# A change to a kernel

A Trainium2 kernel in Tile for eight cores. Each change is traced through the code before it is run; then its result is given, and at the end why.

## The inputs

From the reference program:

~~~python
kernel_name = 'mk_hybrid_d1_jaxref_r8_379b2b'
~~~

The reference program's inputs, by name, type and shape, before any split over the cores:

~~~text
L0_attn_a_x: bfloat16 [4, 512, 128]
L0_attn_a_Wq: bfloat16 [128, 128]
L0_attn_a_Wk: bfloat16 [128, 128]
L0_attn_a_Wv: bfloat16 [128, 128]
L0_attn_a_Wo: bfloat16 [128, 128]
L0_attn_a_bo: bfloat16 [128]
L0_attn_b_A: bfloat16 [256, 16]
L0_attn_b_Bm: bfloat16 [256, 16]
L0_attn_b_Cm: bfloat16 [16, 256]
L0_attn_b_Dv: bfloat16 [256]
L0_attn_b_W_dt: bfloat16 [256, 1]
L0_attn_b_conv_w: bfloat16 [256, 1, 3]
L0_attn_b_W_in: bfloat16 [512, 128]
L0_attn_b_W_out: bfloat16 [128, 256]
L0_ffn_Wg: bfloat16 [8, 128]
L0_ffn_bg: bfloat16 [8]
L0_ffn_bias: bfloat16 [8]
L0_ffn_W1: bfloat16 [8, 512, 128]
L0_ffn_b1: bfloat16 [8, 512]
L0_ffn_W2: bfloat16 [8, 128, 512]
L0_ffn_b2: bfloat16 [8, 128]
L0_ffn_Ws1: bfloat16 [512, 128]
L0_ffn_bs1: bfloat16 [512]
L0_ffn_Ws2: bfloat16 [128, 512]
L0_ffn_bs2: bfloat16 [128]
~~~

## The kernel

This version passes the check below. Parts that the changes do not touch are left out, as marked.

~~~python
import ml_dtypes
import numpy as np
from concourse import bass, mybir
from concourse.kernels.custom_comms.operand import DstId, remote_transfer
from concourse.libnrt import (
    PhysicalAddress,
    get_dma_mask_from_physical,
    logical_to_physical_core_id,
)
BF = mybir.dt.bfloat16
F32 = mybir.dt.float32
AF = mybir.ActivationFunctionType
OP = mybir.AluOpType
AX = mybir.AxisListType
EPS = 1e-5
THR = 1.0
K_ID, K_NEG, K_HM, K_DM, K_N = 0, 128, 256, 272, 288
C_I0, C_I1, C_COS1, C_SIN1, C_N1 = 0, 128, 256, 768, 1280
D_COS2, D_SIN2, D_SOB, D_SPA, D_SOA, D_SPB, D_SIG, D_N2 = 0, 384, 768, 770, 772, 774, 776, 784
SLOTS = ((3, 1), (0, 1), (2, 0), (3, 2), (1, 0))
def input_shard_spec():
    return {"L0_attn_a_x": (("core_a", "core_b"), None, None)}
# ... lines 23 to 36 left out
        def table(fn, slots):
            pos = np.concatenate([SLOTS[i][s] * 128 + np.arange(128, dtype=np.float32) for i in slots])
            return fn(pos[None, :] * inv[(np.arange(128) % 8) // 2][:, None])
# ... lines 40 to 55 left out
def send_arms(tc):
    for arm in tc.SwitchCoreId([mybir.EngineType.Pool], n=512):
        rank = arm.logical % 8
        base = arm.logical - rank
        def to(r, base=base, arm=arm):
            dst = logical_to_physical_core_id(base + r, arm.node_id_4, trn_type="TRN2")
            pa = PhysicalAddress.from_phys(dst)
            src = logical_to_physical_core_id(arm.logical, arm.node_id_4, trn_type="TRN2")
            mask = get_dma_mask_from_physical(src, dst)
            return DstId(rid=pa.rid, pnc=pa.pnc), [1 << b for b in range(16) if mask >> b & 1]
        yield rank, to
def kernel(tc, ins, outs):
# ... lines 68 to 70 left out
    P = lambda n: ins["L0_attn_a_" + n]
    S = lambda n: ins["L0_attn_b_" + n]
# ... lines 73 to 77 left out
    ydr = nc.dram_tensor("ydr", [4, 512, 128], BF)
    V, A, G, T, SP = nc.vector, nc.scalar, nc.gpsimd, nc.tensor, nc.sync
# ... lines 80 to 90 left out
    ):
        cnt = [0]
        def big():
            cnt[0] += 1
            return pbig.tile([128, 1024], F32, name=f"big{cnt[0]}", tag="big")
        turn, held = [0, 0], [False]
        def sm(j, dt=F32):
            cnt[0] += 1
            skip(j)
            k = 1 if held[0] and j == 0 else turn[j]
            return ((psa0, psa1), (psb0, psb1))[j][k].tile(
                [128, 512 if dt == F32 else 1024], dt, name=f"s{cnt[0]}", tag=f"s{j}{k}"
            )
        def skip(j):
            turn[j] = 1 - turn[j]
        def W(shape, dt, name):
            return wp.tile(shape, dt, name=name)
        def mm(o, l, r, st=True, sp=True):
            return T.matmul(o, lhsT=l, rhs=r, start=st, stop=sp, skip_group_check=True)
# ... lines 110 to 115 left out
        W2T = W([128, 4, 9, 128], BF, "W2T")
        WinT = W([128, 512], BF, "WinT")
        w0 = W([128, 9, 512], BF, "w0")
        WoutT = W([128, 2, 128], BF, "WoutT")
# ... lines 120 to 130 left out
        for a in range(3):
# ... lines 132 to 134 left out
            )
        SP.dma_start_transpose(out=WinT[:].unsqueeze(1), in_=S("W_in")[:, :])
        SP.dma_start_transpose(out=WoutT[:], in_=S("W_out")[:, :])
        SP.dma_start_transpose(out=CmT[:], in_=S("Cm")[:, :])
# ... lines 139 to 144 left out
        A.dma_start(out=c1[:], in_=kc1[bass.ds(s_ * 128, 128), :])
        A.preload_act_table(AF.Exp)
        A.dma_start(out=c2[:], in_=kc2[bass.ds(s_ * 128, 128), :])
        G.dma_start(out=kc[:], in_=kc0[:, :])
        boB = W([128, 128], BF, "boB")
        G.dma_start(out=boB[:], in_=P("bo")[:].partition_broadcast(128))
        Wgn = W([8, 128], BF, "Wgn")
        G.dma_start(out=Wgn[:], in_=Fi("Wg")[:, :])
        gb = W([8, 2], BF, "gb")
        G.dma_start(out=gb[:, 0:1], in_=Fi("bg")[:].unsqueeze(1))
        G.dma_start(out=gb[:, 1:2], in_=Fi("bias")[:].unsqueeze(1))
# ... lines 156 to 158 left out
        V.memset(wz[:], 0.0)
        warm = sm(1)
        def keep_warm(n, to=None):
            for _ in range(n):
                mm((to or warm)[:, 0:512], wz[:, 0:128], wz[:])
        keep_warm(9)
        b2z = W([128, 128], BF, "b2z")
        V.memset(b2z[:], 0.0)
# ... lines 167 to 170 left out
        QA = W([128, 16, 256], BF, "QA")
        QB = W([128, 16, 128], BF, "QB")
        KL = W([128, 256], BF, "KL")
        KH = W([128, 2, 256], BF, "KH")
# ... lines 175 to 178 left out
        A.copy(out=QA[0:64, 8:16, :], in_=wz[0:64, 0:256].unsqueeze(1).to_broadcast([64, 8, 256]))
        gram = sm(1)
        for i in range(2):
            mm(gram[:, i * 128 : (i + 1) * 128], wT[:, i, :], wT[:, i, :])
        gsq = W([128, 256], BF, "gsq")
        A.activation(out=gsq[:], in_=gram[:, 0:256], func=AF.Square)
        A.copy(out=QB[0:64, 8:16, :], in_=wz[0:64, 0:128].unsqueeze(1).to_broadcast([64, 8, 128]))
        ST = {}
        def stats_tile(e, tag, nb):
            st = ST[tag] = W([128, nb, 9], F32, f"st{tag}")
            e.memset(st[:], 0.0)
            e.memset(st[:, :, 8:9], 128 * EPS)
        for tag in ("a0", "a1"):
            stats_tile(V, tag, 2)
        def stats(src, nb, tag, between=None):
            st = ST[tag]
            mv = tp.tile([128, nb, 2], F32, name=f"mv{tag}", tag=f"mv{nb}")
            rs = tp.tile([128, nb], F32, name=f"rs{tag}", tag=f"rs{nb}")
            for j in range(nb):
                V.bn_stats(out=st[:, j, 0:6], in_=src[:, j, :])
            if between:
                between()
            for j in range(nb):
                V.bn_aggr(out=mv[:, j, :], in_=st[:, j, :])
            G.tensor_tensor(out=rs[:], in0=mv[:, :, 1], in1=mhalf[:, 0:nb], op=OP.pow)
            return mv, rs
        def normed(dst, src, mv, rs, j):
            return V.tensor_scalar(
                out=dst, in0=src, scalar1=mv[:, j, 0:1], scalar2=rs[:, j : j + 1], op0=OP.subtract, op1=OP.mult
            )
        ident = kc[:, K_ID : K_ID + 128]
        lo = stats(xb[:, 0:2, :], 2, "a0")
        hi = stats(xb[:, 2:4, :], 2, "a1")
        HM = W([128, 16, 128], BF, "HM")
        G.tensor_copy(out=HM[:], in_=kc[:, K_HM : K_HM + 16].unsqueeze(2).to_broadcast([128, 16, 128]))
        AB = W([128, 2, 2, 16], BF, "AB")
        G.dma_start(out=AB[:, 0], in_=S("A")[:, :].rearrange("(a p) n -> p a n", p=128))
        G.dma_start(out=AB[:, 1], in_=S("Bm")[:, :].rearrange("(a p) n -> p a n", p=128))
        Wdt = W([128, 2, 2], BF, "Wdt")
        G.dma_start(out=Wdt[:, 0, :], in_=S("W_dt")[:, :].rearrange("(a p) o -> p (a o)", p=128))
        xh = W([128, 4, 128], BF, "xh")
        def norm_in(*blocks):
            for b in blocks:
                normed(xh[:, b, :], xb[:, b, :], *(lo, hi)[b // 2], b % 2)
# ... lines 223 to 225 left out
        V.tensor_scalar(out=wR[:, :, :, 0], in0=wv[:, :, :, 1], scalar1=-1.0, scalar2=None, op0=OP.mult)
        V.tensor_copy(out=wR[:, :, :, 1], in_=wv[:, :, :, 0])
        norm_in(3, 2)
        wq, wk = wT[:, 0, :], wT[:, 1, :]
        wqr, wkr = (wR[:, i].rearrange("p i t -> p (i t)") for i in range(2))
        sg = W([128, 2], F32, "sg")
        V.tensor_copy(out=sg[:], in_=c2[:, D_SIG : D_SIG + 2])
        for i in range(2):
            V.tensor_copy(out=Va[:, 3 + i, :, 8:9], in_=sg[:, i : i + 1].unsqueeze(1).to_broadcast([128, 16, 1]))
        Fq = sm(1)
        for i in range(2):
            mm(Fq[:, i * 16 : (i + 1) * 16], gsq[:, i * 128 : (i + 1) * 128], kc[:, K_HM : K_HM + 16], i == 0, True)
# ... lines 238 to 243 left out
        xs1 = big()
        xs2 = sm(0)
        for i in (1, 0, 2, 3, 4):
            o = xs1[:, i * 128 : (i + 1) * 128] if i < 3 else xs2[:, (i - 3) * 128 : (i - 2) * 128]
# ... lines 248 to 253 left out
        )
        Ft = sm(1)
        mm(Ft[0:1, 0:32], ones[:], Fm[:].rearrange("p i h -> p (i h)"))
        xT1 = W([128, 384], BF, "xT1")
        xT2 = W([128, 256], BF, "xT2")
        A.copy(out=xT1[:], in_=xs1[:, 0:384])
        V.tensor_copy(out=xT2[:], in_=xs2[:, 0:256])
        V.tensor_copy(out=Fs[:], in_=Ft[0:1, 0:32])
# ... lines 262 to 264 left out
        V.tensor_scalar(out=ok[:], in0=ok[:], scalar1=THR, scalar2=None, op0=OP.is_le)
        V.tensor_reduce(out=safe[:], in_=ok[:], axis=AX.X, op=OP.min)
        qk1 = W([128, 512], BF, "qk1")
        q2 = W([128, 128], BF, "q2")
        pr1, pm1, pq2 = sm(1), big(), big()
        for pp, a, b in ((pr1, wqr, wkr), (pm1, wq, wk)):
            mm(pp[:, 0:256], a, xT1[:, 0:256])
            mm(pp[:, 256:512], b, xT1[:, 128:384])
        for o, a, b in ((0, wqr, wkr), (512, wq, wk)):
            mm(pq2[:, o : o + 128], a, xT2[:, 0:128])
            mm(pq2[:, o + 128 : o + 384], b, xT2[:, 0:256])
        vp = sm(0)
        for i, xv in enumerate((xT1[:, 128:256], xT1[:, 256:384], xT2[:, 0:128], xT2[:, 128:256])):
            mm(vp[:, i * 128 : (i + 1) * 128], xv, wT[:, 2, :])
# ... lines 279 to 281 left out
        A.copy(out=r1[0][:], in_=pr1[:])
        V.tensor_tensor(out=r1[1][:], in0=pm1[:, 0:512], in1=c1[:, C_COS1 : C_COS1 + 512], op=OP.mult)
# ... lines 284 to 287 left out
        V.tensor_tensor(out=r1[2][:], in0=r1[0][:], in1=c1[:, C_SIN1 : C_SIN1 + 512], op=OP.mult)
        V.tensor_tensor(out=qk1[:], in0=r1[1][:], in1=r1[2][:], op=OP.add)
        A.copy(out=r2[0][:], in_=pq2[:, 0:384])
        A.copy(out=r2[1][:], in_=pq2[:, 512:896])
        G.tensor_copy(out=KH[:, 0, :], in_=qk1[:, 256:512])
        G.dma_start(out=Wdt[:, 1, :], in_=S("Dv")[:].rearrange("(a p) -> p a", p=128))
        cwB = W([128, 256, 3], BF, "cwB")
        G.dma_start(
            out=cwB[:].rearrange("p e k -> p (e k)"),
            in_=S("conv_w")[:, :, :].rearrange("e o k -> (e o k)").partition_broadcast(128),
        )
        DvB = W([128, 256], BF, "DvB")
        G.dma_start(out=DvB[:], in_=S("Dv")[:].partition_broadcast(128))
        Winn = W([128, 2, 128], BF, "Winn")
        G.dma_start(out=Winn[:], in_=S("W_in")[256:512, :].rearrange("(a p) d -> p a d", p=128))
        def rope2():
            V.tensor_tensor(out=r2[2][:], in0=r2[0][:], in1=c2[:, D_SIN2 : D_SIN2 + 384], op=OP.mult)
            V.tensor_tensor(out=r2[3][:], in0=r2[1][:], in1=c2[:, D_COS2 : D_COS2 + 384], op=OP.mult)
            V.tensor_tensor(out=q2[:], in0=r2[2][:, 0:128], in1=r2[3][:, 0:128], op=OP.add)
            V.tensor_tensor(out=KL[0:64, :], in0=r2[2][0:64, 128:384], in1=r2[3][0:64, 128:384], op=OP.add)
            V.tensor_tensor(out=KH[64:128, 1, :], in0=r2[2][64:128, 128:384], in1=r2[3][64:128, 128:384], op=OP.add)
        def half(h0):
            return slice(0, 64) if h0 < 8 else slice(64, 128)
        def maskA(h0, n):
            r = half(h0)
            V.tensor_tensor(
                out=QA[r, h0 : h0 + n, :].rearrange("p h (b c) -> p h b c", b=2),
                in0=qk1[r, 0:256].rearrange("p (b c) -> p b c", b=2).unsqueeze(1).to_broadcast([64, n, 2, 128]),
                in1=HM[r, h0 : h0 + n, :].unsqueeze(2).to_broadcast([64, n, 2, 128]),
                op=OP.mult,
            )
        def maskB(h0, n):
            r = half(h0)
            V.tensor_tensor(
                out=QB[r, h0 : h0 + n, :], in0=q2[r, :].unsqueeze(1).to_broadcast([64, n, 128]),
                in1=HM[r, h0 : h0 + n, :], op=OP.mult,
            )
# ... lines 325 to 330 left out
        def softexp(sp, name):
            pT = pp_.tile([128, 8, 128], BF, name=name, tag="pT")
            n = 8 // len(sp)
            for i, t in enumerate(sp):
                A.activation(
                    out=pT[:, i * n : (i + 1) * n, :].rearrange("p u c -> p (u c)"), in_=t[:], func=AF.Exp, scale=0.125
                )
            return pT
        def score_tiles(i):
            return [sm(1), sm(1)] if i % 3 == 2 else [big()]
        def unit(sp, u):
            n = 8 // len(sp)
            return sp[u // n][:, u % n * 128 : (u % n + 1) * 128]
        def scoresA(g, mid):
            sp = score_tiles(g)
            for i in range(4):
                if i == 2:
                    mid()
                h = 4 * g + i
                kk = keys[h // 8]
                mm(unit(sp, 2 * i), kk[K_A], QA[:, h, 128:256], True, False)
                mm(unit(sp, 2 * i), ident, neg, False, True)
                mm(unit(sp, 2 * i + 1), kk[K_O2], QA[:, h, 0:128])
            return sp
        def valuesA(g, pT):
            for i in range(4):
                h = 4 * g + i
                mm(oA[:, :, h, :], pT[:, 2 * i + 1, :], Va[:, 3:5, h, :], g == 0 and i == 0, False)
                mm(oA[:, 0, h, :], pT[:, 2 * i, :], Va[:, 0, h, :], False, True)
        keysB = (K_A, K_B, K_O1)
        def scoresB(g, mid):
            sp = score_tiles(4 + g)
            for i in range(8):
                if i == 4:
                    mid()
                h, k = divmod(8 * g + i, 3)
                mm(unit(sp, i), keys[h // 8][keysB[k]], QB[:, h, :], True, k != 1)
                if k == 1:
                    mm(unit(sp, i), ident, neg, False, True)
            return sp
        def valuesB(g, pT):
            for i in range(8):
                h, k = divmod(8 * g + i, 3)
                mm(oB[:, h, :], pT[:, i, :], Va[:, k, h, :], False, k == 2)
# ... lines 375 to 379 left out
        def gate_weights():
            V.tensor_copy(out=gc[:], in_=Wgn[:, 0:1])
            V.tensor_scalar(out=Wg2[:], in0=Wgn[:], scalar1=gc[:], scalar2=None, op0=OP.subtract)
            V.tensor_tensor(out=Wg2[:, 0:1], in0=gb[:, 0:1], in1=gb[:, 1:2], op=OP.add)
        def gate_weights_T():
            pt = sm(0, BF)
            T.transpose(out=pt[:, 0:8], in_=Wg2[:], identity=ident[0:8, 0:8])
            V.tensor_copy(out=WgT[:], in_=pt[:, 0:8])
        A.copy(out=Va[:, 0, :, 0:8], in_=vh(0))
        for i in range(2):
            A.activation(out=Va[:, 3 + i, :, 0:8], in_=vh(1), func=AF.Copy, scale=sg[:, i : i + 1])
        A.copy(out=Va[:, 1:3, :, 0:8], in_=vp[:, 256:512].rearrange("p (b h d) -> p b h d", b=2, h=16))
        def true_max():
            MA = W([128, 256], BF, "MA")
            MB = W([128, 512], BF, "MB")
# ... lines 395 to 398 left out
            maskB(8, 8)
            pt = sm(1, BF)
            T.transpose(out=pt[:, 0:128], in_=neg, identity=ident)
            V.memset(MB[:], 0.0)
            V.tensor_copy(out=MA[:, 0:128], in_=pt[:, 0:128])
            V.tensor_copy(out=MB[:, 256:384], in_=pt[:, 0:128])
            for o, c in ((MA, 1), (MB, 0)):
                V.tensor_scalar(
                    out=o[:, 128:256], in0=sg[:, c : c + 1].to_broadcast([128, 128]), scalar1=-80000.0, scalar2=None,
                    op0=OP.mult,
                )
# ... lines 410 to 419 left out
            for g in range(8):
# ... lines 421 to 428 left out
                )
            V.tensor_scalar(out=mx[:, 2, :], in0=mx[:, 0, :], scalar1=sg[:, 0:1], scalar2=None, op0=OP.mult)
            V.scalar_tensor_tensor(
                out=mx[:, 2, :], in0=mx[:, 1, :], scalar=sg[:, 1:2], in1=mx[:, 2, :], op0=OP.mult, op1=OP.add
            )
            MT = W([128, 3, 128], BF, "MT")
            V.memset(MT[:], 0.0)
            for c, h in ((64, 0), (0, 8)):
                V.tensor_scalar(out=MT[:, :, c : c + 8], in0=mx[:, :, h : h + 8], scalar1=-1.0, scalar2=None, op0=OP.mult)
                V.scalar_tensor_tensor(
                    out=MT[:, :, c + 8 : c + 16], in0=mx[:, :, h : h + 8], scalar=-1.0, in1=MT[:, :, c : c + 8],
                    op0=OP.mult, op1=OP.subtract,
                )
            pt = sm(1, BF)
            for i in range(3):
                T.transpose(out=pt[:, i * 128 : (i + 1) * 128], in_=MT[:, i, :], identity=ident)
# ... lines 445 to 467 left out
        ov = psa0.tile([128, 512], F32, name="ov", tag="s00")
# ... lines 469 to 475 left out
        def frames():
            tags = ("f00", "f01", "s0", "s1", "f10", "f11")
            st = W([128, 6, 9], F32, "stn")
            G.memset(st[:], 0.0)
            G.memset(st[:, :, 8:9], 128 * EPS)
            for i, tag in enumerate(tags):
                ST[tag] = st[:, i : i + 1, :]
            for f in range(2):
                for j in range(2):
                    G.memset(xt[f][j][:, 0:1], 1.0)
                    G.memset(wr[f][j][:], 0.0)
                    G.memset(wr[f][j][:, 8:9], 1.0)
        def post_attn(j):
            rec = tp.tile([128, 16, 1], F32, name=f"rec{j}", tag="rec")
            at = tp.tile([128, 128], BF, name=f"at{j}", tag="at")
            if j == 0:
                o = oA[:, 0]
            else:
                tot = W([128, 16, 9], F32, "tot")
                V.tensor_tensor(out=tot[:], in0=oB, in1=obs[:], op=OP.add)
                o = tot[:]
            V.reciprocal(out=rec[:], in_=o[:, :, 8:9])
            V.tensor_tensor(
                out=at[:].rearrange("p (h d) -> p h d", h=16), in0=o[:, :, 0:8], in1=rec[:].to_broadcast([128, 16, 8]),
                op=OP.mult,
            )
            if j == 0:
                V.tensor_copy(out=obs[:], in_=oA[:, 1])
            yield
            pt = sm(j, BF)
            T.transpose(out=pt[:, 0:128], in_=at[:], identity=ident)
            atT = tp.tile([128, 128], BF, name=f"atT{j}", tag="atT")
            V.tensor_copy(out=atT[:], in_=pt[:, 0:128])
            yield
            po = sm(j)
            b0, b1 = SLOTS[3 if j else 1]
            mm(po[:, 0:128], c1[:, C_I0 : C_I0 + 128], xb[:, b0, :], True, False)
            mm(po[:, 0:128], c1[:, C_I1 : C_I1 + 128], xb[:, b1, :], False, False)
            mm(po[:, 0:128], atT[:], wT[:, 3, :], False, True)
            V.tensor_tensor(out=x1[:, j, :], in0=po[:, 0:128], in1=boB[:], op=OP.add)
        class FFN:
            def __init__(self, f, j, xin, xout):
                self.f, self.j, self.xin, self.xout = f, j, xin, xout
                self.tag = f"{f}{j}"
                self.hs, self.hb, self.po = {}, {}, {}
                self.side = []
            def norm(self):
                f, j = self.f, self.j
                mv, rs = stats(self.xin[:, j : j + 1, :], 1, "f" + self.tag)
                yield
                normed(xt[f][j][:, 1:128], self.xin[:, j, 1:128], mv, rs, 0)
                yield
                pt = sm(j, BF)
                T.transpose(out=pt[:, 0:128], in_=xt[f][j][:], identity=ident)
                self.xT = W([128, 128], BF, f"xT{self.tag}")
                V.tensor_copy(out=self.xT[:], in_=pt[:, 0:128])
            def logits(self):
                j = self.j
                lg = sm(j)
                mm(lg[:, 0:8], self.xT[:], WgT[:])
                self.ls = tp.tile([128, 8], F32, name=f"ls{self.tag}", tag="ls")
                self.m8 = tp.tile([128, 8], F32, name=f"m8{self.tag}", tag="m8")
                V.tensor_copy(out=self.ls[:], in_=lg[:, 0:8])
                V.max(out=self.m8[:], in_=self.ls[:])
            def gates_a(self):
                self.th = th = tp.tile([128, 8], F32, name=f"th{self.tag}", tag="th")
                A.activation(out=th[:], in_=self.ls[:], func=AF.Tanh, scale=0.5)
            def gates_parts(self):
                f, j, th = self.f, self.j, self.th
                self.wf = W([128, 8], F32, f"wf{self.tag}")
                self.sum = W([128, 128], F32, f"acc{self.tag}")
                V.tensor_scalar(out=th[:], in0=th[:], scalar1=0.5, scalar2=0.5, op0=OP.mult, op1=OP.add)
                yield
                V.scalar_tensor_tensor(
                    out=self.wf[:], in0=self.ls[:], scalar=self.m8[:, 1:2], in1=th[:], op0=OP.is_ge, op1=OP.mult
                )
                yield
                V.tensor_copy(out=wr[f][j][:, 0:8], in_=self.wf[:])
            def gates(self):
                for _ in self.gates_parts():
                    pass
            def gates_T(self):
                f, j = self.f, self.j
                pw = sm(1 - j, BF)
                T.transpose(out=pw[:, 0:128], in_=wr[f][j][:], identity=ident)
                self.wrT = W([128, 128], BF, f"wrT{self.tag}")
                V.tensor_copy(out=self.wrT[:], in_=pw[:, 0:128])
            def up(self, g):
                self.up_mm(g)
                self.up_act(g)
            def up_mm(self, g, lo=0, hi=8):
                hb = self.hb[g] = big()
                for i, (e, t) in enumerate(groups[g]):
                    if lo <= i < hi:
                        mm(hb[:, i * 128 : (i + 1) * 128], W1p[:, e, t * 128 : (t + 1) * 128], self.xT[:])
            def up_act(self, g, lo=0, hi=8):
                hi, hb = min(hi, len(groups[g])), self.hb[g]
                if lo == 0:
                    self.ht = hp.tile([128, 8, 128], BF, name=f"h{self.tag}{g}", tag="h")
                ht = self.ht
                A.activation(
                    out=ht[:, lo:hi, :].rearrange("p i c -> p (i c)"), in_=hb[:, lo * 128 : hi * 128], func=AF.Gelu
                )
                for i in range(lo, hi):
                    self.hs[groups[g][i]] = ht[:, i, :]
            def mm(self, g, swap=False, apart=False, only=None):
                if g not in self.po:
                    po = sm(self.j ^ swap)
                    self.po[g] = [po[:, 0:128], (big() if apart else po)[:, 128:256]]
                es = [e for e, t in groups[g] if t == 3]
                for i, e in enumerate(es):
                    for t in range(4) if only in (None, i) else ():
                        mm(self.po[g][i], self.hs[e, t], W2T[:, t, e, :], t == 0 and (apart or not i), t == 3 and e != 8)
            def last(self):
                po = self.po[4][0]
                mm(po, self.wrT[:], b2z[:], False, not self.side)
                for s in self.side:
                    mm(po, ident, s[:], False, s is self.side[-1])
            def acc_side(self, g, only=None):
                po = self.po[g]
                for i, e in enumerate([e for e, t in groups[g] if t == 3]):
                    if only not in (None, i):
                        continue
                    s = W([128, 128], BF, f"sd{self.tag}{e}")
                    A.activation(
                        out=s[:], in_=po[i], func=AF.Copy, scale=self.wf[:, e : e + 1]
                    )
                    self.side.append(s)
            def acc(self, g, only=None):
                j, po = self.j, self.po[g]
                for i, e in enumerate([e for e, t in groups[g] if t == 3]):
                    if only not in (None, i):
                        continue
                    o, w = po[i], self.wf[:, e : e + 1] if e < 8 else None
                    if e == 8:
                        V.tensor_tensor(out=self.xout[:, j, :], in0=o, in1=self.sum[:], op=OP.add)
                    elif e == 1 and j == 0:
                        self.odd = W([128, 128], F32, f"odd{self.tag}")
                        V.tensor_scalar(out=self.odd[:], in0=o, scalar1=w, scalar2=None, op0=OP.mult)
                    else:
                        s = self.odd if e % 2 and j == 0 else self.sum
                        V.scalar_tensor_tensor(
                            out=s[:], in0=o, scalar=w, in1=s[:] if e else self.xin[:, j, :], op0=OP.mult, op1=OP.add
                        )
            def fold(self):
                V.tensor_tensor(out=self.sum[:], in0=self.sum[:], in1=self.odd[:], op=OP.add)
        x2 = W([128, 2, 128], F32, "x2")
        x3 = W([128, 2, 128], F32, "x3")
        x4 = W([128, 2, 128], BF, "x4")
        f1 = [FFN(0, j, x1, x2) for j in range(2)]
        f2 = [FFN(1, j, x3, x4) for j in range(2)]
        def weights1():
            for a in range(9):
                V.tensor_tensor(out=W1p[:, a, :], in0=W1T[:, a, :], in1=w0[:, a, :], op=OP.subtract)
                if a in (1, 4, 6, 7):
                    b = {1: 0, 4: 2, 6: 5, 7: 7}[a]
                    G.dma_start(
                        out=W1p[0:1, b : a + 1, :].rearrange("p e h -> p (e h)"),
                        in_=Fi("b1")[b : a + 1, :].rearrange("e h -> (e h)").unsqueeze(0),
                    )
                elif a == 8:
                    G.dma_start(out=W1p[0:1, 8, :], in_=Fi("bs1")[:].unsqueeze(0))
                yield
        def chain(*gens):
            for g in gens:
                if callable(g):
                    g()
                    yield
                else:
                    yield from g
                    yield
        Wc = W([128, 4, 256], BF, "Wc")
        WoH = W([128, 2, 128], BF, "WoH")
        wm = W([128, 1], F32, "wm")
        Wa = W([128, 128], BF, "Wa")
        Wgm = W([128, 128], BF, "Wgm")
        M1 = W([128, 128], BF, "M1")
        CmO = W([96, 128], BF, "CmO")
        CmR = W([128, 2, 96], BF, "CmR")
        zt = W([128, 2, 128], BF, "zt")
        zT = W([128, 2, 130], BF, "zT")
        stt = W([96, 2, 128], F32, "stt")
        mt = [W([96, 128], BF, f"mt{j}") for j in range(2)]
        EDG = [W([128, 128], BF, f"edg{j}") for j in range(2)]
        SPt = [W([96, 4], F32, f"spt{j}") for j in range(2)]
        su = [W([96, 128], F32, f"su{j}") for j in range(2)]
        ini = W([96, 2], F32, "ini")
        car = W([96, 1], F32, "car")
        wmR = W([128, 128], BF, "wmR")
        def weights2():
            WdR = W([128, 2, 128], BF, "WdR")
            WdB = W([128, 2, 16], BF, "WdB")
            DvW = W([128, 2, 128], BF, "DvW")
            G.tensor_copy(out=WdR[:], in_=Wdt[:, 0, :].unsqueeze(2).to_broadcast([128, 2, 128]))
            G.tensor_tensor(
                out=WdB[:], in0=AB[:, 1, :, :], in1=Wdt[:, 0, :].unsqueeze(2).to_broadcast([128, 2, 16]), op=OP.mult
            )
            yield
            G.tensor_tensor(
                out=DvW[:], in0=Winn[:], in1=Wdt[:, 1, :].unsqueeze(2).to_broadcast([128, 2, 128]), op=OP.mult
            )
            G.memset(Wa[:], 0.0)
            G.memset(Wgm[:], 0.0)
            G.memset(CmR[:], 0.0)
            G.tensor_copy(
                out=CmR[:].rearrange("p a (k n) -> p a k n", k=3)[:, :, :, 0:16],
                in_=CmT[:].unsqueeze(2).to_broadcast([128, 2, 3, 16]),
            )
            G.memset(zT[:], 0.0)
            yield
            V.tensor_reduce(out=wm[:], in_=WinT[:, 256:512], axis=AX.X, op=OP.add)
            V.tensor_scalar(out=wm[:], in0=wm[:], scalar1=1.0 / 256, scalar2=None, op0=OP.mult)
            yield
            pw = sm(0)
            for a in range(2):
                mm(pw[:, 0:16], WdR[:, a, :], AB[:, 0, a, :], a == 0, a == 1)
            for a in range(2):
                mm(pw[:, 16:32], Winn[:, a, :], WdB[:, a, :], False, a == 1)
            for a in range(2):
                mm(pw[:, 128:256], DvW[:, a, :], WoutT[:, a, :], False, a == 1)
            for a in range(2):
                mm(pw[0:96, 256:384], CmR[:, a, :], WoutT[:, a, :], False, a == 1)
            yield
            V.tensor_copy(out=Wgm[:, 0:16], in_=pw[:, 16:32])
            V.tensor_scalar(
                out=Wa[:, 0:96].rearrange("p (k n) -> p k n", k=3)[:, :, 0:16],
                in0=pw[:, 0:16].unsqueeze(1).to_broadcast([128, 3, 16]), scalar1=wm[:], scalar2=None, op0=OP.mult,
            )
            yield
            A.copy(out=M1[:], in_=pw[:, 128:256])
            A.copy(out=CmO[:], in_=pw[0:96, 256:384])
            yield
            for j in range(2):
                G.memset(EDG[j][:], 0.0)
                G.memset(SPt[j][:], 0.0)
                G.memset(su[j][:], 0.0)
            G.memset(SPt[0][0:16, 1:2], 1.0)
            G.memset(SPt[1][0:64, 0:1], 1.0)
            G.memset(car[:], 1.0)
            G.memset(ini[:], 0.0)
            for r in (32, 64):
                G.memset(ini[r : r + 16, 1:2], 1.0)
                G.tensor_copy(out=ini[r : r + 16, 0:1], in_=sg[r : r + 16, 0:1])
            G.tensor_copy(out=wmR[:], in_=wm[:].to_broadcast([128, 128]))
            for k in range(3):
                G.tensor_tensor(out=Wc[:, k, :], in0=WinT[:, 0:256], in1=cwB[:, :, k], op=OP.mult)
            G.tensor_tensor(out=Wc[:, 3, :], in0=WinT[:, 256:512], in1=DvB[:], op=OP.mult)
            G.tensor_tensor(out=Wc[:, 1, :], in0=Wc[:, 1, :], in1=Wc[:, 3, :], op=OP.subtract)
            for r in (32, 64):
                G.tensor_copy(out=CmZ[r : r + 16, 0, :], in_=CmZ[0:16, 0, :])
            G.tensor_scalar(out=CmZ[:, 1, :], in0=CmZ[:, 0, :], scalar1=-1.0, scalar2=None, op0=OP.mult)
            G.tensor_scalar(out=WoH[:], in0=WoutT[:], scalar1=0.5, scalar2=None, op0=OP.mult)
        steps = [("A", g) for g in range(4)] + [("B", g) for g in range(6)]
        scores = lambda t, mid: (scoresA if t[0] == "A" else scoresB)(t[1], mid)
        side = chain(post_attn(0), f1[0].norm())
        wgen = weights1()
        def late_loads():
            yield
            yield
            G.dma_start(out=b2z[0:8, :], in_=Fi("b2")[:, :])
            G.dma_start(out=b2z[8:9, :], in_=Fi("bs2")[:].unsqueeze(0))
            G.dma_start(out=CmZ[0:16, 0, :], in_=S("Cm")[:, :])
        lw = late_loads()
        w2 = weights2()
        vals = lambda t, p: (valuesA if t[0] == "A" else valuesB)(t[1], p)
        prev = None
        for i, (blk, g) in enumerate(steps):
            if i == 0:
                sps.append(scores(steps[1], no))
            pT = softexp(sps[i], f"pT{i}")
            def mid():
                if i == 4:
                    gate_weights_T()
                if i in (5, 6):
                    next(side)
            if prev:
                vals(*prev)
            if i == 4:
                next(side)
            if i + 2 < len(steps):
                sps.append(scores(steps[i + 2], mid))
            if i == 1:
                frames()
            if i == 3:
                gate_weights()
            prev = ((blk, g), pT)
            if i == 6:
                next(side)
            for _ in range({3: 2, 4: 2, 5: 1, 6: 2}.get(i, 0)):
                next(wgen, None)
            next(lw, None)
            if i in (2, 4):
                next(w2, None)
            if i == 8:
                keep_warm(4, sm(0))
            if i == 9:
                for _ in side:
                    pass
                a_ = f1[0]
        held[0] = False
        A.preload_act_table(AF.Gelu)
        vals(*prev)
        a_.up(0)
        for _ in wgen:
            pass
        zc = [zT[:, j, 1:129] for j in range(2)]
        def ssm_pre(j, ap=None, between=None):
            mv, rs = stats(x2[:, j : j + 1, :], 1, f"s{j}", between)
            yield
            normed(zt[:, j, :], x2[:, j, :], mv, rs, 0)
            yield
            pt = sm(j, BF)
            T.transpose(out=pt[:, 0:128], in_=zt[:, j, :], identity=ident)
            V.tensor_copy(out=zc[j], in_=pt[:, 0:128])
            yield
            ap = (ap or sm)(j)
            mm(ap[:, 0:128], Wa[:], zc[j])
            mm(ap[:, 128:256], wmR[:], zc[j])
            mm(ap[:, 256:384], Wgm[:], zc[j])
            dts = tp.tile([16, 128], F32, name=f"dts{j}", tag="dts")
            A.copy(out=dts[:], in_=ap[0:16, 128:256])
            yield
            V.tensor_tensor(out=su[j][0:16, :], in0=ap[0:16, 256:384], in1=dts[:], op=OP.mult)
            yield
            V.tensor_tensor_scan(
                out=stt[:, j, :], data0=ap[0:96, 0:128], data1=su[j][:], initial=ini[:, j : j + 1], op0=OP.mult, op1=OP.add
            )
        def exchange(cc, j):
            for rank, to in send_arms(tc):
                d, e = to(rank ^ 1)
                me, f = to(rank)
                par = rank & 1
                sem = cc.sems[j].sem
                tr = [
                    remote_transfer(dst_ids=[d], dma_engine_mask=e[i], remote_sem=sem, src=src, dst=dst)
                    for i, (src, dst) in enumerate(
                        [(zt[0:1, j, :], EDG[j][0:1, :]), (zt[127:128, j, :], EDG[j][1:2, :])]
                    )
                ]
                so = 2 * par if j == 0 else 1 - par
                for i, t in enumerate((d, me)[: 2 - j]):
                    m = [q for q in (e, f)[i] if q > e[1]][4 * i : 4 * i + 4]
                    for k, r in enumerate((32, 0)):
                        c = so + k * (1 - j)
                        o = 64 if j and k else 32
                        tr.append(
                            remote_transfer(
                                dst_ids=[t], dma_engine_mask=sum(m[2 * k : 2 * k + 2]), remote_sem=sem,
                                src=stt[r : r + 16, j, 127:128], dst=SPt[j][o : o + 16, c : c + 1],
                            )
                        )
                cc.remote_dma_fused(tr)
            cc.wait_inc(cc.sems[j], 10 - 4 * j, acquire=[EDG[j][:], SPt[j][:]])
        def carries():
            V.tensor_scalar(out=mt[0][:], in0=stt[:, 0, :], scalar1=SPt[0][:, 1:2], scalar2=None, op0=OP.mult)
            yield
            c = [SPt[0][32:48, k : k + 1] for k in range(4)]
            V.scalar_tensor_tensor(out=car[32:48, :], in0=c[1], scalar=c[2], in1=c[3], op0=OP.mult, op1=OP.add)
            yield
            V.tensor_scalar(
                out=mt[1][:], in0=stt[:, 1, :], scalar1=car[:], scalar2=SPt[1][:, 0:1], op0=OP.mult, op1=OP.mult
            )
        def ssm_main(j, D):
            y = sm(0)[:, 0:256]
            for e in range(2):
                es = slice(e * 128, (e + 1) * 128)
                mm(y[:, es], Wc[:, 3, es], zc[j], e == 0, False)
                mm(D[:, es], Wc[:, 0, es], zT[:, j, 0:128], e == 0, False)
                mm(D[:, es], Wc[:, 1, es], zc[j], False, False)
                mm(D[:, es], Wc[:, 2, es], zT[:, j, 2:130], False, False)
            return y
        def ssm_states(j, k, t):
            for e in range(2):
                es = slice(e * 128, (e + 1) * 128)
                mm(t[:, es], CmZ[:, k, es], mt[j][:], False, not k)
        def ssm_post(j, y, D):
            po = sm(j)
            hp_, o = po[:, 128:130], po[:, 0:128]
            def halos():
                so, sp_ = (D_SOB, D_SPA) if j == 0 else (D_SOA, D_SPB)
                mm(hp_, zt[:, 1 - j, :], c2[:, so : so + 2], False, False)
                mm(hp_, EDG[j][:], c2[:, sp_ : sp_ + 2], False, True)
            def copy():
                hl = tp.tile([128, 2], BF, name=f"hl{j}", tag="hl")
                V.tensor_copy(out=hl[:], in_=hp_)
                return hl
            mm(o, zc[j], ident, True, False)
            mm(o, zc[j], M1[:], False, False)
            if j:
                yield
                halos()
                hl = copy()
            ssm_states(j, 0, y)
            th = tp.tile([128, 256], F32, name=f"tg{j}", tag="tg")
            A.activation(out=th[:], in_=y, func=AF.Tanh, scale=0.5)
            t = tp.tile([128, 256], BF, name=f"tz{j}", tag="tz")
            if j:
                yield
            ssm_states(j, 1, D)
            yield
            if not j:
                mm(o, mt[0][:], CmO[:], False, False)
                halos()
                hl = copy()
                yield
            for e in range(2):
                es = slice(e * 128, (e + 1) * 128)
                mm(D[:, e * 128 : e * 128 + 1], Wc[:, 0, es], hl[:, 0:1], False, False)
                mm(D[:, e * 128 + 127 : e * 128 + 128], Wc[:, 2, es], hl[:, 1:2], False, e == 1)
            V.scalar_tensor_tensor(out=t[:], in0=th[:], scalar=1.0, in1=D, op0=OP.add, op1=OP.mult)
            yield
            if j:
                mm(o, mt[1][:], CmO[:], False, False)
            yield
            for e in range(2):
                mm(o, t[:, e * 128 : (e + 1) * 128], WoH[:, e, :], False, e == 1)
            V.tensor_tensor(out=x3[:, j, :], in0=o, in1=x2[:, j, :], op=OP.add)
        def run(gen):
            for _ in gen:
                pass
        SP.dma_start(
            out=ydr[:, :, :].rearrange("b (p c) d -> p b (c d)", p=128),
            in_=W1p[:, 8, :].unsqueeze(1).to_broadcast([128, 4, 512]),
        )
        a_, b_ = f1
        side = chain(post_attn(1), f1[1].norm())
        next(side)
        next(w2)
        a_.up(1)
        a_.logits()
        a_.gates_a()
        next(w2)
        next(side)
        next(w2)
        next(side)
        next(w2)
        next(side)
        a_.gates()
        a_.up(2)
        a_.up(3)
        a_.mm(0)
        a_.mm(1)
        a_.up(4)
        next(side)
        a_.acc(0, 0)
        next(side)
        a_.acc(0, 1)
        a_.mm(2, True)
        a_.acc(1)
        b_.up(0)
        b_.logits()
        a_.acc(2)
        b_.up_mm(1)
        b_.gates_a()
        b_.up_act(1)
        skip(1)
        a_.gates_T()
        a_.mm(3)
        a_.mm(4)
        a_.last()
        b_.up(2)
        bg = b_.gates_parts()
        a_.acc(3)
        next(bg)
        a_.fold()
        next(bg)
        a_.acc(4)
        run(bg)
        run(w2)
        shared = [EDG[0][:], EDG[1][:], SPt[0][:], SPt[1][:], ydr[:, :, :]]
        with tc.collective(replica_groups=[list(range(8))], shared_outs=shared, sems=4) as cc:
            wide = []
            def wide_ap(j):
                wide.append(big())
                return wide[0]
            side = ssm_pre(0, wide_ap)
            next(side)
            b_.up(3)
            b_.mm(0)
            b_.acc(0)
            b_.up(4)
            b_.mm(1)
            b_.acc_side(1)
            next(side)
            b_.gates_T()
            b_.mm(2, True)
            b_.acc_side(2)
            b_.mm(3, apart=True, only=0)
            next(side)
            b_.mm(3, only=1)
            b_.acc(3)
            b_.mm(4)
            next(side)
            b_.last()
            next(side)
            b_.acc(4)
            run(side)
            exchange(cc, 0)
            sB = ssm_pre(1)
            next(sB)
            wb = big()
            DA = wb[:, 512:768]
            yA = ssm_main(0, DA)
            keep_warm(5, wb)
            cg = carries()
            next(cg)
            post = ssm_post(0, yA, DA)
            next(post)
            next(sB)
            next(cg)
            next(post)
            next(sB)
            next(post)
            next(sB)
            next(post)
            next(sB)
            run(post)
            n0 = f2[0].norm()
            next(n0)
            run(sB)
            exchange(cc, 1)
            next(n0)
            a_, b_ = f2
            DB = sm(1)[:, 0:256]
            yB = ssm_main(1, DB)
            keep_warm(3, big())
            post = ssm_post(1, yB, DB)
            next(post)
            run(cg)
            run(n0)
            next(post)
            a_.up_mm(0)
            next(post)
            def send(j):
                for rank, to in send_arms(tc):
                    d, e = to(0)
                    b, s = divmod(rank, 2)
                    blk = 3 - s if j else s
                    cc.remote_dma_fused(
                        [
                            remote_transfer(
                                dst_ids=[d], dma_engine_mask=sum(e[:8]), remote_sem=cc.sems[2 + j].sem,
                                src=x4[:, j, :], dst=ydr[b, blk * 128 : blk * 128 + 128, :],
                            )
                        ]
                    )
                    if rank == 0:
                        cc.wait_inc(cc.sems[2 + j], 64, acquire=[ydr[:, :, :]])
                SP.dma_start(out=out[:, j * 256 : j * 256 + 256, :], in_=ydr[:, j * 256 : j * 256 + 256, :])
            next(post)
            a_.up_act(0)
            a_.up(1)
            next(post)
            run(post)
            a_.logits()
            n1 = b_.norm()
            next(n1)
            a_.gates_a()
            a_.up(2)
            a_.gates()
            a_.mm(0)
            a_.up(3)
            next(n1)
            a_.mm(1)
            run(n1)
            a_.up(4)
            a_.mm(2, True, only=0)
            b_.up(0)
            a_.mm(2, only=1)
            a_.acc(0)
            a_.acc(1)
            b_.logits()
            b_.up_mm(1)
            b_.up_act(1)
            b_.gates_a()
            a_.mm(3)
            a_.acc(2)
            skip(1)
            a_.gates_T()
            b_.up(2)
            a_.mm(4)
            a_.last()
            bg = b_.gates_parts()
            a_.acc(3)
            next(bg)
            a_.fold()
            next(bg)
            a_.acc(4)
            send(0)
            run(bg)
            b_.up(3)
            b_.mm(0)
            b_.acc(0)
            b_.up(4)
            b_.gates_T()
            b_.mm(1)
            b_.acc_side(1)
            b_.mm(2, True)
            b_.acc_side(2)
            b_.mm(3, apart=True)
            b_.acc(3)
            b_.mm(4, True)
            b_.last()
            b_.acc(4)
            send(1)
~~~

## The check

Each version is built for the chip and then run in the instruction-level simulator with its race detector on. The run must end, and the outputs must be finite and agree with the reference within bounds. A version can fail by a data race, a semaphore race, a deadlock, NaN or inf, wrong values, a read of memory that it has not written, or a refusal by the build. The simulator fills memory that was never written with NaN and refuses most reads of bytes that still belong to an earlier tile. Tile gives a tile its slot at its first write; tiles of one tag take their slots in the order in which the code first writes them, while other ready work may be reordered; a deadlock over slots is found when the kernel is built. The race detector takes semaphore waits and drains, with what follows from them, as order. Queue order serves between TensorE's matmuls and transposes, except in the row-tile case below; on another engine it does not order a compute instruction's write after an earlier compute instruction's read, whatever the distance. It also counts as data races, when nothing orders them, two engines on one PSUM bank and 32-partition quadrant, reads included; two matmuls from different row tiles of one tiling mode into one bank and quadrant; and two Pool instructions in which different Q7 cores both read or both write the same 16 partitions, the cores being counted from each operand's start partition. A wait on an engine's compute instruction covers its earlier compute instructions. Most reads of SBUF or PSUM bytes last written under another tensor's name are refused, padding included.

## Change 1, to the kernel above

~~~diff
--- before.py
+++ after.py
@@ -683,28 +683,6 @@
             )
             G.memset(zT[:], 0.0)
             yield
-            V.tensor_reduce(out=wm[:], in_=WinT[:, 256:512], axis=AX.X, op=OP.add)
-            V.tensor_scalar(out=wm[:], in0=wm[:], scalar1=1.0 / 256, scalar2=None, op0=OP.mult)
-            yield
-            pw = sm(0)
-            for a in range(2):
-                mm(pw[:, 0:16], WdR[:, a, :], AB[:, 0, a, :], a == 0, a == 1)
-            for a in range(2):
-                mm(pw[:, 16:32], Winn[:, a, :], WdB[:, a, :], False, a == 1)
-            for a in range(2):
-                mm(pw[:, 128:256], DvW[:, a, :], WoutT[:, a, :], False, a == 1)
-            for a in range(2):
-                mm(pw[0:96, 256:384], CmR[:, a, :], WoutT[:, a, :], False, a == 1)
-            yield
-            V.tensor_copy(out=Wgm[:, 0:16], in_=pw[:, 16:32])
-            V.tensor_scalar(
-                out=Wa[:, 0:96].rearrange("p (k n) -> p k n", k=3)[:, :, 0:16],
-                in0=pw[:, 0:16].unsqueeze(1).to_broadcast([128, 3, 16]), scalar1=wm[:], scalar2=None, op0=OP.mult,
-            )
-            yield
-            A.copy(out=M1[:], in_=pw[:, 128:256])
-            A.copy(out=CmO[:], in_=pw[0:96, 256:384])
-            yield
             for j in range(2):
                 G.memset(EDG[j][:], 0.0)
                 G.memset(SPt[j][:], 0.0)
@@ -716,15 +694,41 @@
             for r in (32, 64):
                 G.memset(ini[r : r + 16, 1:2], 1.0)
                 G.tensor_copy(out=ini[r : r + 16, 0:1], in_=sg[r : r + 16, 0:1])
+            yield
+            V.tensor_reduce(out=wm[:], in_=WinT[:, 256:512], axis=AX.X, op=OP.add)
+            V.tensor_scalar(out=wm[:], in0=wm[:], scalar1=1.0 / 256, scalar2=None, op0=OP.mult)
+            yield
+            pw = sm(0)
+            for a in range(2):
+                mm(pw[:, 0:16], WdR[:, a, :], AB[:, 0, a, :], a == 0, a == 1)
+            for a in range(2):
+                mm(pw[:, 16:32], Winn[:, a, :], WdB[:, a, :], False, a == 1)
+            for a in range(2):
+                mm(pw[:, 128:256], DvW[:, a, :], WoutT[:, a, :], False, a == 1)
+            for a in range(2):
+                mm(pw[0:96, 256:384], CmR[:, a, :], WoutT[:, a, :], False, a == 1)
+            yield
+            V.tensor_copy(out=Wgm[:, 0:16], in_=pw[:, 16:32])
+            V.tensor_scalar(
+                out=Wa[:, 0:96].rearrange("p (k n) -> p k n", k=3)[:, :, 0:16],
+                in0=pw[:, 0:16].unsqueeze(1).to_broadcast([128, 3, 16]), scalar1=wm[:], scalar2=None, op0=OP.mult,
+            )
+            yield
+            A.copy(out=M1[:], in_=pw[:, 128:256])
+            A.copy(out=CmO[:], in_=pw[0:96, 256:384])
+            yield
             G.tensor_copy(out=wmR[:], in_=wm[:].to_broadcast([128, 128]))
-            for k in range(3):
-                G.tensor_tensor(out=Wc[:, k, :], in0=WinT[:, 0:256], in1=cwB[:, :, k], op=OP.mult)
-            G.tensor_tensor(out=Wc[:, 3, :], in0=WinT[:, 256:512], in1=DvB[:], op=OP.mult)
-            G.tensor_tensor(out=Wc[:, 1, :], in0=Wc[:, 1, :], in1=Wc[:, 3, :], op=OP.subtract)
             for r in (32, 64):
                 G.tensor_copy(out=CmZ[r : r + 16, 0, :], in_=CmZ[0:16, 0, :])
             G.tensor_scalar(out=CmZ[:, 1, :], in0=CmZ[:, 0, :], scalar1=-1.0, scalar2=None, op0=OP.mult)
             G.tensor_scalar(out=WoH[:], in0=WoutT[:], scalar1=0.5, scalar2=None, op0=OP.mult)
+        def weights3():
+            for k in range(3):
+                G.tensor_tensor(out=Wc[:, k, :], in0=WinT[:, 0:256], in1=cwB[:, :, k], op=OP.mult)
+            yield
+            G.tensor_tensor(out=Wc[:, 3, :], in0=WinT[:, 256:512], in1=DvB[:], op=OP.mult)
+            G.tensor_tensor(out=Wc[:, 1, :], in0=Wc[:, 1, :], in1=Wc[:, 3, :], op=OP.subtract)
+        w3 = weights3()
         steps = [("A", g) for g in range(4)] + [("B", g) for g in range(6)]
         scores = lambda t, mid: (scoresA if t[0] == "A" else scoresB)(t[1], mid)
         side = chain(post_attn(0), f1[0].norm())
@@ -767,7 +771,8 @@
             if i in (2, 4):
                 next(w2, None)
             if i == 8:
-                keep_warm(4, sm(0))
+                keep_warm(3, sm(0))
+                next(w2)
             if i == 9:
                 for _ in side:
                     pass
@@ -776,8 +781,6 @@
         A.preload_act_table(AF.Gelu)
         vals(*prev)
         a_.up(0)
-        for _ in wgen:
-            pass
         zc = [zT[:, j, 1:129] for j in range(2)]
         def ssm_pre(j, ap=None, between=None):
             mv, rs = stats(x2[:, j : j + 1, :], 1, f"s{j}", between)
@@ -900,7 +903,10 @@
         a_, b_ = f1
         side = chain(post_attn(1), f1[1].norm())
         next(side)
+        for _ in wgen:
+            pass
         next(w2)
+        next(w3)
         a_.up(1)
         a_.logits()
         a_.gates_a()
@@ -941,6 +947,7 @@
         next(bg)
         a_.acc(4)
         run(bg)
+        run(w3)
         run(w2)
         shared = [EDG[0][:], EDG[1][:], SPt[0][:], SPt[1][:], ydr[:, :, :]]
         with tc.collective(replica_groups=[list(range(8))], shared_outs=shared, sems=4) as cc:
~~~

### Trace

1. The diff, hunk by hunk.
 - weights2, first hunk: the `wm`, `pw`, `Wgm`/`Wa` and `M1`/`CmO` segments leave their place after `G.memset(zT[:], 0.0)`. The memsets of `EDG`, `SPt`, `su`, `car`, `ini` move up to it.
 - weights2, second hunk: a `yield` follows the `ini` copies, then the four removed segments, then a tail of `wmR`, `CmZ`, `WoH`. The `Wc` products go to a new generator `weights3`, held as `w3`.
 - Step 8: `keep_warm(4, sm(0))` becomes 3 matmuls, and `next(w2)` is added.
 - After `a_.up(0)`: the drain of `wgen` (tile `W1p`) is removed.
 - After `next(side)` of the second attention half: the drain of `wgen` returns, and `next(w3)` is added.
 - Before the collective: `run(w3)` is added.

2. Do the generator trips still line up? The segments of `weights2` are now: 1 `WdR`/`WdB`, 2 `DvW` to `zT`, 3 memsets, 4 `wm`, 5 `pw`, 6 `Wgm`/`Wa`, 7 `M1`/`CmO`, 8 tail. The calls are i=2, i=4, i=8, then four `next(w2)`, then `run(w2)`. That gives segment 1, 2, 3, then 4 to 7, then 8. `pw = sm(0)` falls at the second of the four calls, as before, and step 8 still takes one `sm(0)`. The turns of tags s00/s01 are unchanged.

3. Are the moved memsets safe on Pool? `ini[r : r + 16, 0:1]` reads `sg`, written by `V.tensor_copy(out=sg[:], ...)` long before step 8. `ini` is cleared over 96 partitions (core 2 writes 32..47), then written from partition 32 (core 0). Tile records this write-after-write on one tile and emits the semaphore, and the pair's order and adjacency are kept. `SPt` and `EDG` are complete before the list `shared` is used. Memsets of fp32 and bf16 SBUF are legal for Pool.

4. Is `Wc` complete before use? `next(w3)` writes `Wc[:, 0..2]` from `WinT` and `cwB`. `run(w3)` writes `Wc[:, 3]` from `WinT` and `DvB`, then subtracts it from `Wc[:, 1]`. The first reader is `ssm_main(0, DA)`, inside the collective. Every operand starts at partition 0, so each core reads its own writes; Pool operands are all SBUF. This closes at `run(w3)`.

5. Does the tail still follow its inputs? `wmR` reads `wm` from segment 4. `CmZ[0:16, 0, :]` is loaded by `late_loads` on its third advance, i=2, and the copies come in segment 8. Both producers precede in code, so Tile gives the waits.

6. What has `wgen` done when its old drain is gone? `{3: 2, 4: 2, 5: 1, 6: 2}` advances it 2+2+1+2 = 7 times: a = 0, 1, 2, 3, 4, 5, 6. Bias rows 0 to 6 go out at a = 1, 4, 6. `W1p[:, 7, :]` and `W1p[:, 8, :]` are still unwritten.

7. Does a reader stand between the old drain and the new one? `a_.up(0)` preceded the old drain too. The definition of `groups` is left out, but this call did not move relative to the seven trips. `a_.up(1)` follows the new drain. There is another reader after `run`:
`SP.dma_start(out=ydr[...], in_=W1p[:, 8, :].unsqueeze(1).to_broadcast([128, 4, 512]))`.
It stands before `side = chain(post_attn(1), f1[1].norm())`, before `next(side)`, and so before the new `for _ in wgen`.

8. Who writes `W1p[:, 8, :]` before that DMA? The printed writers are `V.tensor_tensor(out=W1p[:, a, :], ...)` at a = 8 and `Fi("bs1")` into partition 0. Both are now traced after the DMA. Tile takes dependencies from code order, so it holds the a = 8 write behind the DMA's read; it cannot make the read wait for a later write. The DMA reads 512 bf16 on each of 128 partitions that no printed line has written. The allocation of `W1p` is left out, and no printed line clears it.

9. Could the contents be harmless because `ydr` is overwritten? `send` overwrites only rank 0's `ydr`, and every rank copies its `ydr` to `out`. The fill must therefore be finite on the others, and the read itself occurs on all eight cores.

10. Remaining places: `f1[0]` reads expert 7 and the shared expert in `a_.up(3)` and `a_.up(4)`, after the drain. Three warming matmuls write an otherwise unused `sm(0)`, so no value changes.

11. The generators, slots and Pool moves hold. The one fault is that the fill of `ydr` now precedes the write of `W1p[:, 8, :]`, on every schedule. The forecast is a read of memory never written. Only an unseen clear or other write of `W1p[:, 8, :]` before the DMA would prevent it.

Verdict before the run: it reads memory that it has not written, or goes out of bounds (chance of passing: 5 in 100).

### Result

The version read memory that it had not written, or went out of bounds.

~~~text
concourse.bass_interp.WorkerFailure: Worker process crashed during simulation: 1 (exit code 1), 2 (exit code 1), 3 (exit code 1), 4 (exit code 1), 5 (exit code 1), 6 (exit code 1), 7 (exit code 1), 8 (exit code 1)
Worker 1 raised RuntimeError: Attempt to read data for sbuf tensor W1p_483 (id: 70) accessed memory that's uninitialized
(The other workers' errors are in this exception's `raised`, and on stderr.)
~~~

## Trying a fix

Steps 7 and 8 found this fault. The message's uninitialized sbuf tensor `W1p_483` is the `W1p` whose slice `W1p[:, 8, :]` fills `ydr`. A repair can trace a = 8 before that read; moving the DMA keeps the later drain.

~~~diff
--- before.py
+++ after.py
@@ -897,8 +897,4 @@
             for _ in gen:
                 pass
-        SP.dma_start(
-            out=ydr[:, :, :].rearrange("b (p c) d -> p b (c d)", p=128),
-            in_=W1p[:, 8, :].unsqueeze(1).to_broadcast([128, 4, 512]),
-        )
         a_, b_ = f1
         side = chain(post_attn(1), f1[1].norm())
@@ -906,4 +902,8 @@
         for _ in wgen:
             pass
+        SP.dma_start(
+            out=ydr[:, :, :].rearrange("b (p c) d -> p b (c d)", p=128),
+            in_=W1p[:, 8, :].unsqueeze(1).to_broadcast([128, 4, 512]),
+        )
         next(w2)
         next(w3)
~~~

The drain now traces a = 7 and 8 first, so Tile makes the fill wait for the Vector write of all 128 partitions and for the `bs1` row. The fill still precedes the collective that shares `ydr`. No tile, PSUM turn or generator count changes. The remaining risk is a race among the moved Pool instructions that the early crash hid; their pairs resemble those of the passing kernel, so it weighs little. Chance of passing: 87 in 100.

The patched version passed the check.

The run confirms that placing the fill behind the drain of `wgen` is enough; the patched version was not run on a chip. The race among the moved Pool instructions that the forecast weighed did not appear. The patch cures the fault and keeps the whole change, the later drain included. It gives up only the fill's earlier place in code, ahead of the second `post_attn`. The code shows no other place to mend.

## Why change 1 failed

Tile orders by code order: a write traced later waits for the read, not the reverse. In the kernel before the change, `for _ in wgen: pass` after `a_.up(0)` wrote slices 7 and 8 before the fill; that drain protected the DMA. The message names no instruction. That it is this DMA follows from the patched version, which differs from the failing one only in the DMA's place. The rule against reading unwritten memory is the checker's.

On a chip (not run) the fill would carry leftover SBUF bytes. `send` overwrites all of rank 0's `ydr`; the other seven ranks copy the leftovers to `out`. Whether those outputs matter is not printed, so harm is unclear.

The trace in hindsight. The forecast was right. Steps 6 to 8 decided it, and they hold. Recounted: segments 4 to 7 on the four `next(w2)` calls, `pw` on the second, the third advance of `late_loads` at i=2, and bias rows 0 to 6 at a = 1, 4, 6 all hold, and the patched version passes with them unchanged. Step 10 puts expert 7 and the shared expert in `a_.up(3)` and `a_.up(4)`, which rests on `groups`, left out; step 8 rested on the unseen allocation of `W1p`. The message settles the latter: `W1p` still held unwritten bytes when read.

To carry over. When the drain of a generator that writes a tile is moved later, list every reader of that tile between the old and new place, including a DMA that uses a slice merely as filler.
